# A change to a kernel

A Trainium2 kernel in raw Bass. Each change is traced through the code before it is run; then its result is given, and at the end why.

## The inputs

From the reference program:

~~~python
kernel_name = 'mk_seq_preln_d4_jaxref_r8_6b16f7'
~~~

The reference program's inputs, by name, type and shape:

~~~text
L0_attn_x: float32 [8, 512, 128]
L0_attn_Wq: float32 [128, 128]
L0_attn_Wk: float32 [128, 64]
L0_attn_Wv: float32 [128, 64]
L0_attn_memory: float32 [64, 64]
L0_attn_memory_norm: float32 [64]
L0_attn_memory_weight: float32 [1]
L0_ffn_gate_v: float32 [8, 128]
L0_ffn_gate_g: float32 [8]
L0_ffn_gate_b: float32 [8]
L0_ffn_w1_v: float32 [8, 512, 128]
L0_ffn_w1_g: float32 [8, 512]
L0_ffn_b1: float32 [8, 512]
L0_ffn_w2_v: float32 [8, 128, 512]
L0_ffn_w2_g: float32 [8, 128]
L0_ffn_b2: float32 [8, 128]
L1_attn_qK: float32 [128, 128]
L1_attn_qV: float32 [128, 128]
L1_attn_kK: float32 [128, 128]
L1_attn_kV: float32 [128, 128]
L1_attn_vK: float32 [128, 128]
L1_attn_vV: float32 [128, 128]
L1_attn_pK: float32 [128, 128]
L1_attn_pV: float32 [128, 128]
L1_attn_fK: float32 [512, 128]
L1_attn_fV: float32 [512, 128]
L1_ffn_Wg: float32 [128, 6]
L1_ffn_bg: float32 [6]
L1_ffn_W1: float32 [6, 128, 256]
L1_ffn_b1: float32 [6, 256]
L1_ffn_W2: float32 [6, 256, 128]
L1_ffn_b2: float32 [6, 128]
L2_attn_fw_in_w: float32 [512, 128]
L2_attn_fw_conv_w: float32 [256, 1, 4]
L2_attn_fw_conv_b: float32 [256]
L2_attn_fw_xproj_w: float32 [40, 256]
L2_attn_fw_dt_w: float32 [256, 8]
L2_attn_fw_dt_b: float32 [256]
L2_attn_fw_Alog: float32 [256, 16]
L2_attn_fw_Dp: float32 [256]
L2_attn_fw_out_w: float32 [128, 256]
L2_attn_bw_in_w: float32 [512, 128]
L2_attn_bw_conv_w: float32 [256, 1, 4]
L2_attn_bw_conv_b: float32 [256]
L2_attn_bw_xproj_w: float32 [40, 256]
L2_attn_bw_dt_w: float32 [256, 8]
L2_attn_bw_dt_b: float32 [256]
L2_attn_bw_Alog: float32 [256, 16]
L2_attn_bw_Dp: float32 [256]
L2_attn_bw_out_w: float32 [128, 256]
L2_attn_proj_w: float32 [128, 256]
L2_attn_proj_b: float32 [128]
L2_attn_ln_w: float32 [128]
L2_attn_ln_b: float32 [128]
L2_ffn_gate_W: float32 [128, 8]
L2_ffn_W1: float32 [8, 128, 64]
L2_ffn_b1: float32 [8, 64]
L2_ffn_W2: float32 [8, 64, 128]
L2_ffn_b2: float32 [8, 128]
L2_ffn_Ws1: float32 [128, 64]
L2_ffn_bs1: float32 [64]
L2_ffn_Ws2: float32 [64, 128]
L2_ffn_bs2: float32 [128]
L2_ffn_route_scale: float32 []
L3_attn_Wq: float32 [128, 128]
L3_attn_Wk: float32 [128, 128]
L3_attn_Wv: float32 [128, 128]
L3_ffn_gate_w: float32 [16, 128]
L3_ffn_expert_bias: float32 [16]
L3_ffn_w_gate: float32 [16, 128, 128]
L3_ffn_w_up: float32 [16, 128, 128]
L3_ffn_w_down: float32 [16, 128, 128]
L3_ffn_shared_gate_w: float32 [128, 128]
L3_ffn_shared_up_w: float32 [128, 128]
L3_ffn_shared_down_w: float32 [128, 128]
~~~

## The kernel

This version passes the check below. Parts that the changes do not touch are left out, as marked.

~~~python
from contextlib import ExitStack
import concourse.bass as bass
from concourse import mybir
F32 = mybir.dt.float32
BF16 = mybir.dt.bfloat16
ALU = mybir.AluOpType
ACT = mybir.ActivationFunctionType
AX = mybir.AxisListType
P = 128
NB = 8
L = 512
T = NB * L
NT = T // P
TC = L // P
# ... lines 15 to 23 left out
    def __init__(self, eng, sem, base=0):
        self.eng, self.sem, self.value = eng, sem, base
# ... lines 26 to 73 left out
def layer_norm(nc, S, src, dst, finish=None):
    call = S.ln_calls
# ... lines 76 to 80 left out
    base = NB * call
    with ExitStack() as ctx:
        sq = [ctx.enter_context(nc.sbuf_tensor(f"ln_sq{call}_{k}", [P, L], F32)) for k in range(2)]
        parts = ctx.enter_context(nc.sbuf_tensor(f"ln_parts{call}", [P, 96], F32))
        part = ctx.enter_context(nc.sbuf_tensor(f"ln_part{call}", [P, NT], BF16))
        rest = ctx.enter_context(nc.sbuf_tensor(f"ln_rest{call}", [P, NT], F32))
        rows = ctx.enter_context(nc.sbuf_tensor(f"ln_rows{call}", [96, P], BF16))
        std = ctx.enter_context(nc.sbuf_tensor(f"ln_std{call}", [P, NT], F32))
        v = ctx.enter_context(nc.sbuf_tensor(f"ln_v{call}", [P, NT], F32))
        rstd = ctx.enter_context(nc.sbuf_tensor(f"ln_rstd{call}", [P, NT], F32))
        mean = ctx.enter_context(nc.psum_tensor(f"ln_mean{call}", [P, 4, L], F32))
        spread = mean
        var = ctx.enter_context(nc.psum_tensor(f"ln_var{call}", [P, NT], F32))
        turned = ctx.enter_context(nc.psum_tensor(f"ln_turned{call}", [96, P], F32))
# ... lines 95 to 105 left out
        def _(pe):
# ... lines 107 to 127 left out
            pe.wait_ge(S.ln_rstd, call + 1)
            nc.tensor.transpose(turned[:, :], parts[:, :], S.ident[:, :]).then_inc(S.ln_turned, 1)
            pe.wait_ge(S.setup_step, 6)
            pe.wait_ge(S.ln_rows, call + 1)
# ... lines 132 to 138 left out
        def _(dve):
# ... lines 140 to 145 left out
            dve.wait_ge(S.ln_std, call + 1)
            chain = Chain(dve, S.ln_step, 8 * call)
# ... lines 148 to 160 left out
            dve.wait_ge(S.ln_turned, call + 1)
            nc.vector.tensor_copy(rows[:, :], turned[:, :]).then_inc(S.ln_rows, 1)
            with dve.Fori(0, NB) as c:
# ... lines 164 to 166 left out
                if finish is not None:
# ... lines 168 to 180 left out
        def _(pool):
            for buf in clears:
                nc.gpsimd.memset(buf[:, :], 0.0).then_inc(S.cleared, 1)
            if call == 0:
                build_selectors(nc, S, pool)
def gates(nc, S, f, h):
    E, EG, K, kind = f.E, f.EG, f.K, f.kind
    with ExitStack() as ctx:
# ... lines 189 to 207 left out
        def wide(col):
            return col[:, :].rearrange("p (t o) -> p t o", o=1).to_broadcast([P, NT, E])
# ... lines 210 to 212 left out
        def _(pe):
# ... lines 214 to 220 left out
            for c in range(NB):
                if c >= 2:
                    pe.wait_ge(f.turned_copied, c - 1)
                    if f.b2 is not None:
# ... lines 225 to 245 left out
        def _(dve):
# ... lines 247 to 253 left out
            elif kind == "sigmoid":
# ... lines 255 to 268 left out
            else:
                step(nc.vector.tensor_scalar(picked[:, :, :], rank[:, :, :], float(K), None, ALU.is_lt))
                if kind == "softmax":
                    step(nc.vector.tensor_reduce(top[:, :], key[:, :, :], AX.X, ALU.max))
                    nc.vector.tensor_tensor(score[:, :, :], key[:, :, :], wide(top),
# ... lines 274 to 280 left out
                step(nc.vector.tensor_tensor(gate[:, :, 0:E], picked[:, :, :], wide(total), ALU.mult))
# ... lines 282 to 291 left out
            if f.b2 is not None:
# ... lines 293 to 297 left out
def experts(nc, S, f, h):
    U, R, LAG = len(f.units), 4, 2
    gated = f.units[0].up is not None
# ... lines 301 to 308 left out
    with ExitStack() as ctx:
# ... lines 310 to 323 left out
        def _(pe):
            with pe.Fori(0, NB) as c:
                for step in range(U + LAG):
# ... lines 327 to 336 left out
                    if step >= LAG:
# ... lines 338 to 341 left out
                        nc.tensor.matmul(y[:, :], unit.w2, s[:, u % R, :], start=(u == 0),
                                         stop=(u == U - 1 and f.b2 is None)).then_inc(f.used, 1)
# ... lines 344 to 348 left out
                if f.b2 is not None:
# ... lines 350 to 352 left out
        def _(act):
            with act.Fori(0, NB) as c:
                for u, unit in enumerate(f.units):
# ... lines 356 to 358 left out
                    nc.scalar.activation(a[:, u % R, :], hid[:, slot, :], f.func,
                                         bias=unit.bias if unit.bias is not None else 0.0,
                                         scale=unit.scale if unit.scale is not None else 1.0).then_inc(f.activated, 1)
        @block.vector
        def _(dve):
# ... lines 364 to 374 left out
            with dve.Fori(0, NB) as c:
# ... lines 376 to 386 left out
                if f.b2 is not None:
                    dve.wait_ge(f.summed, c + 1)
                else:
                    dve.wait_ge(f.used, U * c + 2 * U)
                nc.vector.tensor_tensor(S.x[:, chunk(c)], S.x[:, chunk(c)], y[:, :], ALU.add).then_inc(f.added, 1)
def normalise_weights(nc, S, f):
    E, HT = f.E, 4
    with ExitStack() as ctx:
        sq = [ctx.enter_context(nc.sbuf_tensor(f"wn_sq{k}", [P, L], F32)) for k in range(2)]
        norm1 = ctx.enter_context(nc.sbuf_tensor("wn_norm1", [P, E * HT], F32))
        norm2 = ctx.enter_context(nc.sbuf_tensor("wn_norm2", [P, E * D], F32))
        normr = ctx.enter_context(nc.sbuf_tensor("wn_normr", [P, E], F32))
        ss1 = ctx.enter_context(nc.psum_tensor("wn_ss1", [P, L], F32))
        ss2 = ctx.enter_context(nc.psum_tensor("wn_ss2", [P, E * D], F32))
        ssr = ctx.enter_context(nc.psum_tensor("wn_ssr", [P, L], F32))
        block = ctx.enter_context(nc.Block())
        jobs = [f.w1[:, j * L:(j + 1) * L] for j in range(E)] + [f.w2[:, j * L:(j + 1) * L] for j in range(E)]
        @block.scalar
        def _(act):
            act.wait_ge(f.loaded, 16 * f.n_loads)
            for n, w in enumerate(jobs + [f.router]):
                if n >= 2:
                    act.wait_ge(f.wn_summed, n - 1)
                nc.scalar.activation(sq[n % 2][:, 0:w.shape[1]], w, ACT.Square).then_inc(f.wn_squared, 1)
            act.wait_ge(f.wn_summed, 2 * E + 1)
            nc.scalar.activation(norm1[:, :], ss1[:, 0:E * HT], ACT.Sqrt).then_inc(f.wn_rooted, 1)
            nc.scalar.activation(norm2[:, :], ss2[:, :], ACT.Sqrt).then_inc(f.wn_rooted, 1)
            nc.scalar.activation(normr[:, :], ssr[:, 0:E], ACT.Sqrt).then_inc(f.wn_rooted, 1)
        @block.tensor
        def _(pe):
            for n in range(2 * E + 1):
                pe.wait_ge(f.wn_squared, n + 1)
                if n < E:
                    for t in range(HT):
                        last = nc.tensor.matmul(ss1[:, n * HT + t:n * HT + t + 1], sq[n % 2][:, t * P:(t + 1) * P],
                                                S.ones[:, 0:1], start=True, stop=True)
                elif n < 2 * E:
                    e = n - E
                    for t in range(HT):
                        last = nc.tensor.matmul(ss2[:, e * D:(e + 1) * D], S.ones[:, :],
                                                sq[n % 2][:, t * D:(t + 1) * D], start=(t == 0), stop=(t == HT - 1))
                else:
                    last = nc.tensor.matmul(ssr[:, 0:E], S.ones[:, :], sq[n % 2][:, 0:E], start=True, stop=True)
                last.then_inc(f.wn_summed, 1)
        @block.vector
        def _(dve):
            step = Chain(dve, f.step)
            dve.wait_ge(f.wn_rooted, 3)
            for norm, gain in ((norm1, f.g1), (norm2, f.g2), (normr, f.router_gain)):
                step(nc.vector.tensor_scalar(norm[:, :], norm[:, :], 1e-12, None, ALU.max))
                step(nc.vector.reciprocal(norm[:, :], norm[:, :]))
                step(nc.vector.tensor_tensor(norm[:, :], norm[:, :], gain, ALU.mult))
            assert step.value == f.prep_steps - 1
            step(nc.vector.tensor_copy(f.scale1[:, :], norm1[:, :]))
            nc.vector.tensor_tensor(f.router, f.router, normr[:, :], ALU.mult).then_inc(f.prep_done, 1)
            w2 = f.w2[:, :].rearrange("p (e t d) -> p e t d", e=E, t=HT)
            nc.vector.tensor_tensor(w2, w2, norm2[:, :].rearrange("p (e o d) -> p e o d", e=E, o=1)
                                    .to_broadcast([P, E, HT, D]), ALU.mult).then_inc(f.prep_done, 1)
H, DH = 16, 8
ROWS = 9 * DH
MAX_AT = 96
MASKED = -1e30
BEHIND = 4
class Attention:
    pass
def new_attention(nc, S, name, KVH, causal):
    a = Attention()
    a.name, a.KVH, a.causal = name, KVH, causal
    a.scale = float(DH) ** -0.5
    a.q_rows = nc.dram_tensor(f"{name}_q_rows", (H, ROWS, T), BF16).ap()
    a.k_rows = nc.dram_tensor(f"{name}_k_rows", (KVH, ROWS, T), BF16).ap()
    a.v = nc.dram_tensor(f"{name}_v_rows", (T, KVH * DH), F32).ap()
    a.max_rows = nc.dram_tensor(f"{name}_max_rows", (2, 4, 12, L), BF16).ap()
    a.pv = nc.dram_tensor(f"{name}_pv_rows", (NB, 4, P, L), F32).ap()
    return a
def attention_semaphores(S):
    s, sem = State(), S.sem
    s.calls = 0
    s.stack = [[sem(f"at_stack{k}{g}") for g in range(4)] for k in range(2)]
    s.v_loaded = [sem("at_v0"), sem("at_v1")]
# ... lines 467 to 472 stand in the diff
    s.max_turned = sem("at_max_turned")
    s.max_parts = sem("at_max_parts")
    s.max_copied = sem("at_max_copied")
    s.max_step = sem("at_max_step")
    s.max_stored = sem("at_max_stored")
    s.max_loaded = [sem("at_max_l0"), sem("at_max_l1")]
    s.st_done = sem("at_st_done")
    s.exp_done = sem("at_exp_done")
    s.pv_done = sem("at_pv_done")
    s.evacuated = sem("at_evacuated")
    s.pv_stored = [sem("at_pv_s0"), sem("at_pv_s1")]
    s.step = sem("at_step")
    S.at = s
    S.setup_primes += [(s.maxed, 2), (s.exp_done, 2), (s.pv_done, 2), (s.evacuated, 2)]
def attend(nc, S, a):
    s, KVH, HK = S.at, a.KVH, H // a.KVH
    call = s.calls
    s.calls += 1
    with ExitStack() as ctx:
        def sb(name, shape, dt=F32):
            return ctx.enter_context(nc.sbuf_tensor(f"{a.name}_{name}", shape, dt))
        def ps(name, shape):
            return ctx.enter_context(nc.psum_tensor(f"{a.name}_{name}", shape, F32))
        q = [sb(f"q{k}", [P, H, L], BF16) for k in range(2)]
        kk = [sb(f"k{k}", [P, KVH, L], BF16) for k in range(2)]
        v_in = [sb(f"v_in{k}", [P, TC, KVH * DH]) for k in range(2)]
        v = [sb(f"v{k}", [P, TC, KVH, 32]) for k in range(2)]
        prob = [sb(f"prob{k}", [P, 4, 2 * L]) for k in range(2)]
        top = sb("top", [P, TC, H])
        max_rest = sb("max_rest", [P, TC, 4])
        max_part = sb("max_part", [P, TC, 4, 4], BF16)
        max_row = [sb(f"max_row{k}", [16, L], BF16) for k in range(2)]
        pv_sb = [sb(f"pv_sb{k}", [P, L]) for k in range(2)]
        if a.causal:
            mask_q = sb("mask_q", [P, P], BF16)
            mask_k = sb("mask_k", [P, P], BF16)
        st = ps("st", [P, 2, 2 * L])
        sc = ps("sc", [P, 2, L])
        pv = ps("pv", [P, 2, L])
        block = ctx.enter_context(nc.Block())
        if a.causal:
# ... lines 514 to 519 stand in the diff
            body(0, True, False, 0)
            body(1, True, True, 1)
            with eng.Fori(1, NB // 2) as i:
                for k in range(2):
                    body(2 * i + k, True, True, k)
            body(NB, False, True, 0)
        def waves(b, A, B):
            for w in range(8):
                if w < BEHIND:
                    yield w, (b - 1 if B else None), w + 8 - BEHIND, 1
                else:
                    yield w, (b if A else None), w - BEHIND, 0
        nB = call * NB
        @block.sync
# ... lines 534 to 540 stand in the diff
                alone(sp, S)
                sp.dma_start(q[k][0:ROWS, 4 * g:4 * g + 4, :],
                             a.q_rows[4 * g:4 * g + 4, :, chunk(b)].rearrange("h r n -> r h n")).then_inc(s.stack[k][g], 16)
                n = 4 // HK
                sp.dma_start(kk[k][0:ROWS, n * g:n * g + n, :],
                             a.k_rows[n * g:n * g + n, :, chunk(b)].rearrange("h r n -> r h n")).then_inc(s.stack[k][g], 16)
            def store(b, g):
                sp.wait_ge(s.evacuated, (nB + b) * 4 + g + 3)
                alone(sp, S)
                sp.dma_start(a.pv[bass.ds(b, 1), g].rearrange("o p n -> (o p) n"),
                             pv_sb[g % 2][:, :]).then_inc(s.pv_stored[g % 2], 16)
            def load_v(b, k, first=False):
                if not first:
                    sp.wait_ge(s.v_ready, nB + b - 1)
                alone(sp, S)
                sp.dma_start(v_in[k][:, :, :], a.v[chunk(b), :].rearrange("(t p) c -> p t c", p=P)
                             ).then_inc(s.v_loaded[k], 16)
            def body(b, A, B, k):
                first = isinstance(b, int) and b == 0
                last = isinstance(b, int) and b == NB - 1
                if A and not last:
                    for g in range(2):
                        load(b + 1, g, 1 - k, first=first)
                    load_v(b + 1, 1 - k, first=first)
                for g in range(1, 4):
                    if B:
                        store(b - 1, g)
                    if A and not last and g < 3:
                        load(b + 1, g + 1, 1 - k, first=first)
                if A:
                    store(b, 0)
# ... lines 572 to 577 stand in the diff
                for k in range(2):
                    body(2 * i + k, True, True, k)
            body(NB - 2, True, True, 0)
            body(NB - 1, True, True, 1)
            body(NB, False, True, 0)
            for k in range(2):
# ... lines 584 to 595 stand in the diff
            if a.causal:
                nc.gpsimd.memset(mask_q[:, :], 0.0).then_inc(s.step, 1)
                nc.gpsimd.memset(mask_k[:, :], 0.0).then_inc(s.step, 1)
                pool.wait_ge(s.step, 2 * call + 4)
                nc.gpsimd.affine_select(out=mask_q[:, :], in_=mask_q[:, :], compare_op=ALU.is_ge, fill=MASKED,
                                        base=0, pattern=[[-1, P]], channel_multiplier=1).then_inc(s.step, 1)
                nc.gpsimd.affine_select(out=mask_k[:, :], in_=mask_k[:, :], compare_op=ALU.is_ge, fill=MASKED,
                                        base=0, pattern=[[1, P]], channel_multiplier=-1).then_inc(s.step, 1)
            def split(b, g):
                most = top[:, :, 4 * g:4 * g + 4]
                pool.wait_ge(s.maxed, (nB + b) * 64 + 16 * g + 16 + 2)
                pool.wait_ge(s.max_turned, 4 * (nB + b) + g)
                alone(pool, S)
                chain = Chain(pool, s.max_step, 5 * (4 * (nB + b) + g) + call + 1)
                chain(nc.gpsimd.tensor_scalar(max_rest[:, :, :], most, -1.0, None, ALU.mult))
                alone(pool, S)
                chain(nc.gpsimd.tensor_copy(max_part[:, :, 0, :], max_rest[:, :, :]))
                alone(pool, S)
                chain(nc.gpsimd.tensor_tensor(max_rest[:, :, :], max_rest[:, :, :], max_part[:, :, 0, :], ALU.subtract))
                alone(pool, S)
                chain(nc.gpsimd.tensor_copy(max_part[:, :, 1, :], max_rest[:, :, :]))
                alone(pool, S)
                nc.gpsimd.tensor_tensor(max_part[:, :, 2, :], max_rest[:, :, :], max_part[:, :, 1, :], ALU.subtract
                                        ).then_inc(s.max_parts, 1)
                pool.sem_inc(s.max_step, 1)
            def body(b, A, B, k):
                if not A:
                    return
                pool.wait_ge(s.v_loaded[k], 16 * ((nB + b) // 2 + 1) if isinstance(b, int)
                             else 16 * (nB // 2) + 8 * (b - k) + 16)
                if not (isinstance(b, int) and b < 2):
                    pool.wait_ge(s.pv_done, (nB + b) * 8 - 6)
                alone(pool, S)
                nc.gpsimd.tensor_copy(v[k][:, :, :, 0:DH], v_in[k][:, :, :].rearrange("p t (h d) -> p t h d", d=DH)
                                      ).then_inc(s.v_ready, 1)
                for g in range(4):
                    split(b, g)
                    pool.wait_ge(s.max_copied, 4 * (nB + b) + g + 1)
                    alone(pool, S)
                    nc.gpsimd.dma_start(a.max_rows[k, g], max_row[g % 2][0:12, :]).then_inc(s.max_stored, 16)
                    pool.wait_ge(s.max_stored, 64 * (nB + b) + 16 * g + 16)
                    alone(pool, S)
                    nc.gpsimd.dma_start(q[k][MAX_AT:MAX_AT + 3, 4 * g:4 * g + 4, :].rearrange("r h n -> r (h n)"),
                                        a.max_rows[k, g].rearrange("(i h) n -> i (h n)", i=3)).then_inc(s.max_loaded[k], 16)
            steps(pool, body)
        @block.tensor
        def _(pe):
            if a.causal:
                pe.wait_ge(s.step, 2 * call + 6)
            def score_tile(b, n, t, k):
                pe.wait_ge(s.maxed, (nB + b) * 64 + 4 * n + t + 1)
                if t == 0 and n % 4 == 1 and not (isinstance(b, int) and b == 0 and call == 0 and n < 4):
                    pe.wait_ge(s.max_copied, 4 * (nB + b) + n // 4)
                if n % 4 == 0 and t == 0:
                    pe.wait_ge(s.stack[k][n // 4], 32 * ((nB + b) // 2 + 1) if isinstance(b, int)
                               else 16 * nB + 16 * (b - k) + 32)
                w = (t + 1) * P if a.causal else L
                last = nc.tensor.matmul(sc[:, t % 2, 0:w], q[k][0:MAX_AT, n, t * P:(t + 1) * P], kk[k][0:MAX_AT, n // HK, 0:w],
                                        start=True, stop=not a.causal)
                if a.causal:
                    last = nc.tensor.matmul(sc[:, t % 2, t * P:w], S.ident_b[:, :], mask_q[:, :], start=False, stop=True)
                last.then_inc(s.scored, 1)
            def scores_of_keys(bb, w, j, k):
                g, kp = w // 2, w % 2
                n = 4 * g + j
                if kp == 0 and j == 0:
                    pe.wait_ge(s.max_loaded[k], 64 * ((nB + bb) // 2) + 16 * g + 16 if isinstance(bb, int)
                               else 32 * nB + 32 * (bb - k) + 16 * g + 16)
                pe.wait_ge(s.exp_done, (nB + bb) * 32 + 4 * w + j + 1)
                for kt in range(2):
                    col, first, wide = SPAN[kp][kt]
                    key = (2 * kp + kt) * P
                    last = nc.tensor.matmul(st[:, j % 2, col:col + wide], kk[k][:, n // HK, key:key + P],
                                            q[k][:, n, first:first + wide], start=True, stop=not a.causal)
                    if a.causal:
# ... lines 671 to 692 stand in the diff
                pe.wait_ge(s.maxed, reduced)
                for t in range(TC):
                    last = nc.tensor.matmul(sc[0:16, 0, t * P:(t + 1) * P], max_part[:, t, :, :].rearrange("p i h -> p (i h)"),
                                            S.ident_b[:, :], start=True, stop=True)
                last.then_inc(s.max_turned, 1)
# ... lines 698 to 720 stand in the diff
                            if w > 0 and A:
                                turn(b, w // 2 - 1, (nB + b) * 64 + 8 * w + 2 + 1 + 2)
                            elif w == 0 and B:
                                turn(b - 1, 3, (nB + b) * 64 + (2 + 1 if A else 0) + 2)
            steps(pe, body)
        @block.scalar
        def _(act):
            def exps(bb, w):
                kp = w % 2
                act.wait_ge(s.pv_done, (nB + bb) * 8 + w + 1)
                for j in range(4):
                    act.wait_ge(s.st_done, (nB + bb) * 32 + 4 * w + j + 1)
                    nc.scalar.activation(prob[w % 2][:, j, 0:width(kp)], st[:, j % 2, 0:width(kp)], ACT.Exp,
                                         scale=a.scale).then_inc(s.exp_done, 1)
            def evacuate(bb, g):
                act.wait_ge(s.pv_done, (nB + bb) * 8 + 2 * g + 2 + 2)
                if not (isinstance(bb, int) and bb == 0 and call == 0 and g < 2):
                    act.wait_ge(s.pv_stored[g % 2], 32 * (nB + bb) + 16 * (g // 2))
                nc.scalar.activation(pv_sb[g % 2][:, :], pv[:, g % 2, :], ACT.Copy).then_inc(s.evacuated, 1)
            def body(b, A, B, k):
                for w, bb, wb, odd in waves(b, A, B):
                    if bb is not None:
                        exps(bb, wb)
                        if wb % 2 == 0 and wb > 0:
                            evacuate(bb, wb // 2 - 1)
                    if w == BEHIND and B:
                        evacuate(b - 1, 3)
            steps(act, body)
        @block.vector
        def _(dve):
            for k in range(2):
                for g in range(4):
                    n = KVH // 4
                    nc.vector.memset(kk[k][64:P, n * g:n * g + n, :], 1.0).then_inc(s.k_ready, 1)
            def copy_rows(b, g):
                dve.wait_ge(s.max_turned, 4 * (nB + b) + g + 1)
                if not (isinstance(b, int) and b == 0 and call == 0 and g < 2):
                    dve.wait_ge(s.max_stored, 16 * (4 * (nB + b) + g - 1))
                nc.vector.tensor_copy(max_row[g % 2][:, :], sc[0:16, 0, :]).then_inc(s.max_copied, 1)
            def body(b, A, B, k):
                if not A:
                    copy_rows(b - 1, 3)
                    return
                for n in range(H):
                    for t in range(TC):
                        w = (t + 1) * P if a.causal else L
                        dve.wait_ge(s.scored, (nB + b) * 64 + 4 * n + t + 1)
                        nc.vector.tensor_reduce(top[:, t, n:n + 1], sc[:, t % 2, 0:w], AX.X, ALU.max
                                                ).then_inc(s.maxed, 1)
                    if n % 4 == 0:
                        if n > 0:
                            copy_rows(b, n // 4 - 1)
                        elif B:
                            copy_rows(b - 1, 3)
            steps(dve, body)
def split3(chain, eng, src, rest, parts, between=lambda: None):
    chain(eng.tensor_copy(parts[:, 0, :], src))
    chain(eng.tensor_tensor(rest, src, parts[:, 0, :], ALU.subtract))
    between()
    chain(eng.tensor_copy(parts[:, 1, :], rest))
    return eng.tensor_tensor(parts[:, 2, :], rest, parts[:, 1, :], ALU.subtract)
def store_parts(sp, dst, c, parts, heads, of_q, sem):
    for i in range(3):
        for j in range(3):
            r = DH * (3 * i + j)
            sp.dma_start(dst[:, r:r + DH, chunk(c)], parts[:, i if of_q else j, :]).then_inc(sem, 16)
STORES = 16 * 19
def projection_semaphores(S):
    s, sem = State(), S.sem
    s.calls, s.q_steps = 0, 0
    s.h_copied = sem("pj_h")
    s.projected = sem("pj_projected")
    s.copied = sem("pj_copied")
    s.q_parts, s.k_parts = sem("pj_q_parts"), sem("pj_k_parts")
    s.q_step, s.k_step = sem("pj_q_step"), sem("pj_k_step")
    s.stored = [sem("pj_stored0"), sem("pj_stored1")]
    S.pj = s
    S.setup_primes += [(s.copied, 3), (s.q_parts, 2), (s.k_parts, 2), (s.stored[0], STORES), (s.stored[1], STORES)]
def layer0_project(nc, S, inp, a):
    s, sem = S.pj, S.sem
# ... lines 801 to 804 left out
    KV = a.KVH * DH
    with ExitStack() as ctx:
# ... lines 807 to 815 left out
        qp, kp = [sb(f"qp{k}", [P, 3, L], BF16) for k in range(2)], [sb(f"kp{k}", [KV, 3, L], BF16) for k in range(2)]
# ... lines 817 to 823 left out
        def _(sp):
# ... lines 825 to 833 left out
            with sp.Fori(0, NB // 2) as i:
                for k in range(2):
# ... lines 836 to 845 left out
                    store_parts(sp, a.k_rows, c, kp[k], a.KVH, False, s.stored[k])
# ... lines 847 to 897 left out
        def _(pool):
            with pool.Fori(0, NB // 2) as i:
                for k in range(2):
# ... lines 901 to 908 left out
                    split3(chain, nc.gpsimd, kf[k][:, :], k_rest[:, :], kp[k],
# ... lines 910 to 956 left out
def combine(nc, S, a, dst, weight=None):
    sem, nm = S.sem, a.name
# ... lines 959 to 961 left out
    with ExitStack() as ctx:
# ... lines 963 to 966 left out
        rows = a.pv.rearrange("b g (j r) n -> (b g j) r n", j=4)
# ... lines 968 to 991 left out
        def _(dve):
            dve.wait_ge(den_loaded, 16)
            nc.vector.reciprocal(den[:, :], den[:, :]).then_inc(inverse, 1)
            for b in range(NB):
# ... lines 996 to 998 left out
                if weight is None:
# ... lines 1000 to 1012 left out
    s, sem = State(), S.sem
# ... lines 1014 to 1026 left out
def pattention(nc, S, name, src, keys, values, groups, a=None, merge=None):
    s, pj = S.pt, S.pj
    call = s.calls
# ... lines 1030 to 1032 left out
    first = [sum(groups[:g]) for g in range(ng)]
    scale = float(D) ** -0.5
    c0, t0 = NB * call, NT * call
    if a is not None:
        pc, s0 = NB * pj.calls, 4 * STORES * pj.calls
        pj.calls += 1
    with ExitStack() as ctx:
# ... lines 1040 to 1044 left out
        prob = sb("prob", [P, 4, nt, P])
# ... lines 1046 to 1048 left out
        if a is not None:
            qf, kf, vf = ([sb(f"{n}f{k}", [P, L]) for k in range(2)] for n in "qkv")
            qp, kp = ([sb(f"{n}p{k}", [P, 3, L], BF16) for k in range(2)] for n in "qk")
# ... lines 1052 to 1058 left out
        if a is not None:
            @block.sync
            def _(sp):
                with sp.Fori(0, NB // 2) as i:
                    for k in range(2):
# ... lines 1064 to 1073 left out
                        store_parts(sp, a.k_rows, c, kp[k], a.KVH, False, pj.stored[k])
# ... lines 1075 to 1077 left out
        def _(pool):
# ... lines 1079 to 1082 left out
            def split_k(c, i, k):
# ... lines 1084 to 1087 left out
                split3(chain, nc.gpsimd, kf[k][:, :], k_rest[:, :], kp[k],
# ... lines 1089 to 1091 left out
            with pool.Fori(0, NB // 2 - 1) as i:
                for k in range(2):
                    copy_h(2 * i + 2 + k, k)
                    if a is not None:
                        split_k(2 * i + k, i, k)
            if a is not None:
# ... lines 1098 to 1100 left out
        def _(pe):
            if s.loaded_count:
                pe.wait_ge(s.loaded, s.loaded_count)
            with pe.Fori(0, NB // 2) as i:
                for u in range(10):
# ... lines 1106 to 1112 left out
                    if u >= 2:
# ... lines 1114 to 1116 left out
                        for n in range(nt):
                            last = nc.tensor.transpose(tp[:, v % 2, n * P:(n + 1) * P], prob[:, v % 4, n, :],
                                                       S.ident[:, :])
                        last.then_inc(s.turned, 1)
                        if v % 4 == 3:
# ... lines 1122 to 1124 left out
                            if a is not None:
# ... lines 1126 to 1143 left out
        def _(act):
            with act.Fori(0, NB // 2) as i:
                for u in range(10):
                    if u < 8:
                        act.wait_ge(s.negated, tile(i, u) + 1)
                        act.wait_ge(s.turned, tile(i, u) + 1)
                        for g in range(ng):
                            last = nc.scalar.activation(
                                prob[:, u % 4, first[g]:first[g] + groups[g], :],
                                sc[:, u % 2, first[g] * P:(first[g] + groups[g]) * P].rearrange("p (n m) -> p n m", m=P),
# ... lines 1154 to 1156 left out
                    if u >= 2:
# ... lines 1158 to 1165 left out
                        if v % 4 == 3 and a is not None:
# ... lines 1167 to 1177 left out
        def _(dve):
# ... lines 1179 to 1185 left out
            def norm(i, u):
# ... lines 1187 to 1189 left out
                for g in range(ng):
                    p = prob[:, u % 4, first[g]:first[g] + groups[g], :]
                    last = nc.vector.tensor_scalar(p, p, inv[:, u % 4, g:g + 1], None, ALU.mult)
                last.then_inc(s.normed, 1)
            with dve.Fori(0, NB // 2) as i:
                negate(i, 0)
                for u in range(8):
# ... lines 1197 to 1199 left out
                    if a is None and u == 7:
# ... lines 1201 to 1203 left out
                    if a is not None and u >= 6:
# ... lines 1205 to 1245 left out
def layer2_mamba(nc, S, inp):
    sem = S.sem
# ... lines 1248 to 1252 left out
    with ExitStack() as ctx:
# ... lines 1254 to 1257 left out
        with ExitStack() as inner:
# ... lines 1259 to 1337 left out
            def h_of(b, off=0, n=L):
                return S.h[:, bass.ds(b * L + off, n)]
# ... lines 1340 to 1395 left out
            def pe_unit(b, d, first, last_unit):
                U = 2 * b + d
                nb, nd = (b, 1) if d == 0 else (b + 1, 0)
                for n in range(STATES):
# ... lines 1400 to 1405 left out
                    elif not first:
                        pe_gate_sum(U - 1, 1 - d, STATES - LAG + n)
                    if n == 4 and not first:
                        nc.tensor.wait_ge(soft_read, 2 * U + 1)
                        pe_out(U - 1, 1 - d)
                    if n == 5 and not first and d == 0:
# ... lines 1412 to 1458 left out
            def act_unit(b, d, first, last_unit):
# ... lines 1460 to 1462 left out
                for n in range(STATES):
# ... lines 1464 to 1467 left out
                    if n == 6 and not first and d == 0:
# ... lines 1469 to 1534 left out
            def dve_unit(b, d, first, last_unit):
                U = 2 * b + d
                nd = 1 - d
                for n in range(STATES):
# ... lines 1539 to 1543 left out
                    if n == 2 and not first:
                        dve_gated(U - 1, nd)
                    if n == 4 and not first:
# ... lines 1547 to 1646 left out
def layer3_attention(nc, S, inp):
    sem = S.sem
    scale = float(D) ** -0.5
    with ExitStack() as ctx:
# ... lines 1651 to 1709 left out
        with ExitStack() as inner:
# ... lines 1711 to 1715 left out
            def over_batches(col, w):
                return col[:, 0:w].rearrange("p (o w) -> p o w", o=1).to_broadcast([P, NB, w])
# ... lines 1718 to 1791 left out
def new_mixture(S, name, kind, E, EG, K, func, units, factor=1.0, prep_steps=0):
    sem = S.sem
# ... lines 1794 to 1814 left out
    f.primes = [(s, units) for s in (f.activated, f.multiplied, f.scaled, f.used) if s is not None] + [(f.added, 1)]
# ... lines 1816 to 1822 left out
def load_b2(S, f, b2, src, E, shared=None):
    for part in range(3):
        load(S, f, b2[SELW * part:SELW * part + E, :], src)
        if shared is not None:
# ... lines 1827 to 1910 left out
def build(nc, inp, out, stages):
    S = State()
    with ExitStack() as ctx:
        def sb(name, shape, dt=F32):
            return ctx.enter_context(nc.sbuf_tensor(name, shape, dt))
        def sem(name):
            handle = nc.alloc_semaphore(name=name)
            handles.append(handle)
            return handle
        handles = []
        S.sem = sem
# ... lines 1922 to 1934 left out
        first = ExitStack()
        def sb_first(name, shape, dt=F32):
            return first.enter_context(nc.sbuf_tensor(name, shape, dt))
# ... lines 1938 to 1952 left out
        first.close()
# ... lines 1954 to 1971 left out
        last = ExitStack()
# ... lines 1973 to 2053 left out
~~~

## The check

Each version is built for the chip and then run in the instruction-level simulator with its race detector on. The run must end, and the outputs must be finite and agree with the reference within bounds. A version can fail by a data race, a semaphore race, a deadlock, NaN or inf, wrong values, a read of memory that it has not written, or a refusal by the build. The simulator fills memory that was never written with NaN and refuses most reads of bytes that still belong to an earlier tile.

## Change 1, to the kernel above

~~~diff
--- before.py
+++ after.py
@@ -467,6 +467,7 @@
     s.ready = sem("at_ready")
     s.q_ready = sem("at_q_ready")
     s.k_ready = sem("at_k_ready")
+    s.zeroed = sem("at_zeroed")
     s.v_ready = sem("at_v_ready")
     s.scored = sem("at_scored")
     s.maxed = sem("at_maxed")
@@ -514,6 +515,11 @@
             SPAN = [[(0, 0, L), (L, P, L - P)], [(0, 2 * P, 2 * P), (2 * P, 3 * P, P)]]
         else:
             SPAN = [[(0, 0, L), (L, 0, L)]] * 2
+        if a.causal:
+            PIECES = [[(0, 0, 2 * P), (0, 2 * P, 2 * P), (1, 0, P + P // 2), (1, P + P // 2, P + P // 2)],
+                      [(0, 0, P), (0, P, P), (1, 0, P)]]
+        else:
+            PIECES = [[(0, 0, 2 * P), (0, 2 * P, 2 * P), (1, 0, 2 * P), (1, 2 * P, 2 * P)]] * 2
         def width(kp):
             return sum(w for _, _, w in SPAN[kp])
         def steps(eng, body):
@@ -534,7 +540,8 @@
         def _(sp):
             def load(b, g, k, first=False):
                 if first:
-                    sp.wait_ge(s.q_ready, 8 * call + 4 * k + g + 1)
+                    if k == 0:
+                        sp.wait_ge(s.q_ready, 4 * call + g + 1)
                     sp.wait_ge(s.k_ready, 8 * call + 4 * k + g + 1)
                 else:
                     sp.wait_ge(s.st_done, (nB + b - 2) * 32 + 8 * g + 8)
@@ -572,6 +579,9 @@
             for g in range(4):
                 load(0, g, 0, first=True)
             load_v(0, 0, first=True)
+            for r in (ROWS, ROWS + 28):
+                sp.dma_start(q[1][r:r + 28, :, :], q[0][P - 28:P, :, :]).then_inc(s.zeroed, 16)
+            sp.wait_ge(s.zeroed, 32 * call + 32)
             body(0, True, False, 0)
             body(1, True, True, 1)
             with sp.Fori(1, NB // 2 - 1) as i:
@@ -584,12 +594,12 @@
                 sp.wait_ge(s.pv_stored[k], 16 * 2 * (nB + NB))
         @block.gpsimd
         def _(pool):
+            for g in range(4):
+                nc.gpsimd.memset(q[0][:, 4 * g:4 * g + 4, :], 0.0).then_inc(s.q_ready, 1)
+            nc.gpsimd.memset(max_part[:, :, :, :], 0.0).then_inc(s.max_step, 1)
             for k in range(2):
-                for g in range(4):
-                    nc.gpsimd.memset(q[k][:, 4 * g:4 * g + 4, :], 0.0).then_inc(s.q_ready, 1)
                 nc.gpsimd.memset(v[k][:, :, :, :], 0.0).then_inc(s.ready, 1)
             pool.wait_ge(s.ready, 2 * call + 2)
-            nc.gpsimd.memset(max_part[:, :, :, :], 0.0).then_inc(s.max_step, 1)
             pool.wait_ge(s.max_step, 5 * 4 * nB + call + 1)
             for k in range(2):
                 nc.gpsimd.memset(v[k][:, :, :, DH:DH + 1], 1.0).then_inc(s.step, 1)
@@ -671,22 +681,26 @@
                         last = nc.tensor.matmul(st[:, j % 2, col:col + P], S.ident_b[:, :], mask_k[:, :],
                                                 start=False, stop=True)
                 last.then_inc(s.st_done, 1)
-            def products(bb, w, k, kt):
+            def products(bb, w, k, piece):
                 g, kp = w // 2, w % 2
-                if kt == 0:
+                pieces = PIECES[kp]
+                if piece >= len(pieces):
+                    return
+                kt, off, wide = pieces[piece]
+                if piece == 0:
                     pe.wait_ge(s.exp_done, (nB + bb) * 32 + 4 * w + 4 + 2)
-                if kp == 0 and kt == 0:
-                    pe.wait_ge(s.evacuated, (nB + bb) * 4 + g + 1)
-                if w == 0 and kt == 0:
-                    pe.wait_ge(s.v_ready, nB + bb + 1)
-                col, first, wide = SPAN[kp][kt]
+                    if kp == 0:
+                        pe.wait_ge(s.evacuated, (nB + bb) * 4 + g + 1)
+                    if w == 0:
+                        pe.wait_ge(s.v_ready, nB + bb + 1)
+                col, first = SPAN[kp][kt][0] + off, SPAN[kp][kt][1] + off
                 for j in range(4):
-                    last = nc.tensor.matmul(pv[32 * j:32 * j + 32, g % 2, first:L],
+                    last = nc.tensor.matmul(pv[32 * j:32 * j + 32, g % 2, first:first + wide],
                                                 v[k][:, 2 * kp + kt, (4 * g + j) // HK, :],
-                                                prob[w % 2][:, j, col:col + wide], start=(kp == 0 and kt == 0),
+                                                prob[w % 2][:, j, col:col + wide], start=(kp == 0 and piece == 0),
                                                 stop=(kp == 1 and kt == 1), tile_position=(0, 32 * j),
                                                 skip_group_check=True)
-                if kt == 1:
+                if piece == len(pieces) - 1:
                     last.then_inc(s.pv_done, 1)
             def turn(b, g, reduced):
                 pe.wait_ge(s.max_parts, 4 * (nB + b) + g + 1)
@@ -698,23 +712,16 @@
             def body(b, A, B, k):
                 for w, bb, wb, odd in waves(b, A, B):
                     kb = k ^ odd
-                    def some_products(kt):
-                        if w == BEHIND:
-                            if B:
-                                products(b - 1, 7, k ^ 1, kt)
-                        elif bb is not None:
-                            products(bb, wb - 1, kb, kt)
                     for j in range(4):
                         if bb is not None:
                             scores_of_keys(bb, wb, j, kb)
-                        if j == 2 and w % 2 == 0:
-                            some_products(1)
                         if A:
                             score_tile(b, 2 * w + j // 2, 2 * j % 4, k)
-                        if j == 1:
-                            some_products(0)
-                        if j == 2 and w % 2 == 1:
-                            some_products(1)
+                        if w == BEHIND:
+                            if B:
+                                products(b - 1, 7, k ^ 1, j)
+                        elif bb is not None:
+                            products(bb, wb - 1, kb, j)
                         if A:
                             score_tile(b, 2 * w + j // 2, 2 * j % 4 + 1, k)
                         if j == 1 and w % 2 == 0:
~~~

### Trace

1. The diff, hunk by hunk.
   - A new semaphore `s.zeroed` ("at_zeroed").
   - A `PIECES` table of (kt, off, wide).
   - `load(first)`: `q_ready` is awaited only for `k == 0`, at `4 * call + g + 1`.
   - SP: two DMAs from `q[0][100:128]` into `q[1][72:100]` and `q[1][100:128]`, then a wait at `32 * call + 32`.
   - Pool: the memsets of `q[1]` are dropped, and the `max_part` memset moves ahead of the `ready` wait.
   - `products`: up to four pieces per wave into `pv`, with `start` on piece 0 of kp 0 and the `pv_done` increment on the last piece.
   - PE `body`: piece j is issued at j, between the two score tiles.

2. `q_ready` counts. Pool now increments 4 per call, for `q[0]` only. In call 0 the waits are 1, 2, 3, 4 for g = 0..3; in call 1 they are 5..8, and 4 remain from call 0. No prime on `q_ready` is printed in `attention_semaphores`. Waits and increments agree.

3. Are the DMA source bytes zero and final? `load(0, g, 0, first=True)` for g = 0..3 puts all four `q_ready` waits on SP before the copies, so all of `q[0]` is memset by then. Later writers of `q[0]` are the loads, rows 0:72, and the pool DMA, rows 96:99 (`MAX_AT:MAX_AT + 3`). Rows 100:128 are touched by neither, so loads in flight do not overlap the source. 28 + 28 rows from 72 reach exactly 128.

4. Who covers `q[1]` before its first read? Rows 72:128 come from the copies, rows 0:72 from `load(1, g, 1)`, rows 96:99 are later overwritten. SP waits for `zeroed`, 32 per call; two DMAs of 16 mean the full sum of both is needed, so no partial count passes. The loads into `q[1]` are issued after that wait. PE's first `q[1]` read in `score_tile(1, 0, 0, 1)` waits on `stack[1][0]`, which those loads raise. The pool DMA into `q[1][96:99]` follows `max_stored`, `max_copied`, `max_turned` and the scores of block 1, hence the same wait. `scores_of_keys` follows `max_loaded[1]`. All 128 rows are written and ordered. `kk[1]` keeps its `k_ready` wait.

5. Do the DMAs block anything or break a rule? They go SBUF to SBUF, partitions lead on both sides, same dtype, contiguous rows. The SP wait depends only on these two transfers, so it cannot cycle. They have no `alone` in front; its body is left out, but the printed `store_parts` DMAs also carry none, and no wait stands directly before the new ones.

6. `max_part` memset. `max_step` at call start is 20·nB + call, and the memset makes it +1. The wait `5 * 4 * nB + call + 1` still follows, before any `split`. The `ready` wait still precedes the memset of ones into `v`. The move changes no order that matters.

7. Coverage of `PIECES`. Causal kp 0: `SPAN` (0, 0, 512) is cut into columns 0:256 and 256:512. (512, 128, 384) is cut at off 0 (prob 512:704, pv 128:320) and off 192 (prob 704:896, pv 320:512). Kp 1: (0, 256, 256) gives pv 256:384 and 384:512; (256, 384, 128) gives pv 384:512. Non-causal: 256 + 256 for each kt. Every column occurs once per key tile, inside the span.

8. Is `start` on only the first 256 columns enough? `pv[:, g % 2, :]` is 512 fp32, one 2 KiB bank. The Trainium skill's PSUM page says a first matmul clears the written bits of the whole bank across the quadrants it writes, and that a later matmul without the flag overwrites where the bit is clear. Each j has its own 32-partition quadrant. Piece 0 clears the bank for quadrant j and sets columns 0:256; piece 1 finds 256:512 clear and overwrites; pieces 2 and 3 then find set bits and add. Stale sums of group g-2 do not survive. Kp 1 only adds. No other tensor lives in that bank: st takes four banks, sc two, pv two.

9. `pv_done` count. The last piece is index 3, or 2 for causal kp 1, where j = 3 returns early. One increment per wave, 8 per block, as before. It sits on the j = 3 matmul of the last piece; the skill's TensorE page states that matmuls complete in program order, so it covers all pieces.

10. Can the new positions deadlock? At slot wb, j = 0, piece 0 of wave wb-1 needs all exps of wave wb-1 (`4 * w + 4 + 2`, prime 2). Their st tiles were issued in the previous slot, and ACT's `pv_done` wait for them reaches only products of wave wb-3. Example: wb = 3 needs exps of wave 2, which need products of wave 0, issued in slot 1. Closed.

11. Last piece at j = 3. `scores_of_keys(wb, 3)` before it needs exps 0 and 1 of wave wb, whose `pv_done` wait reaches products of wave wb-2, finished in the prior slot. ACT's `evacuate(bb, wb // 2 - 1)` comes after all four exps of wave wb; besides that `pv_done` wait, those need only `st_done` up to j = 3, which PE issues ahead of the last piece, or in the causal case (last piece at j = 2) soon after it. No cycle.

12. The seam at w = 4. `products(b - 1, 7, k ^ 1, j)` runs beside `scores_of_keys(b, 0, j)`. The latter at j = 0 needs exps 0..2 of (b-1, 7); the piece needs the fourth, already fed. `exps(b, 0)` needs products through (b-1, 6), done at w = 3; `evacuate(b - 1, 3)` follows. At b = 0, B is false and nothing is issued; at b = NB, bb is None at w = 4 and the pieces still run.

13. The other waits of piece 0. `evacuated >= 4 * bb + g + 1` with prime 2 asks for group g-2, whose evacuation precedes the exps of wave 2g-1 on ACT. For g = 1 it is (b-1, 3), evacuated after `exps(b, 0)`, while the products of wave 2 stand at slot 7. `v_ready` for block b comes from pool's body b, whose `pv_done` wait needs only the products of block b-2. These waits remain nested under piece 0, ahead of every piece.

14. `turn`, `score_tile` and their `maxed` values keep their relative order: two tiles per j, then the turn at j = 1. One more semaphore is allocated; the total cannot be formed from the printed lines.

15. Forecast: no fault found. The riskiest new access is piece 1, which writes columns 256:512 without `start`; the bank-wide clear by piece 0 in the same quadrant closes it. The zero copy into `q[1]` is closed by the `zeroed` wait ahead of `load(1, ...)`. A pass is expected.

Verdict before the run: it passes the check (chance of passing: 88 in 100).

### Result

The version passed the check. It also gave the right result on a Trainium2 chip.

## Why change 1 passed

A near version produced NaN or inf:

~~~text
NonfiniteError: a1_den has 623 nonfinite elements, 0.95062255859375%
~~~

From that version to this one:

~~~diff
--- before.py
+++ after.py
@@ -698,5 +698,5 @@
                     last = nc.tensor.matmul(pv[32 * j:32 * j + 32, g % 2, first:first + wide],
                                                 v[k][:, 2 * kp + kt, (4 * g + j) // HK, :],
-                                                prob[w % 2][:, j, col:col + wide], start=(kp == 0 and kt == 0),
+                                                prob[w % 2][:, j, col:col + wide], start=(kp == 0 and piece == 0),
                                                 stop=(kp == 1 and kt == 1), tile_position=(0, 32 * j),
                                                 skip_group_check=True)
~~~

The riskiest place is two column pieces sharing one bank and one 32-partition quadrant. `pv[32 * j:32 * j + 32, g % 2, ...]` is 512 fp32, one 2 KiB bank. The deciding rule is the Trainium skill's PSUM page: a matmul with the first flag clears the written bits of the whole bank over its quadrants, not the data, and a later matmul without it overwrites where the bit is clear. `start=(kp == 0 and piece == 0)` flags piece 0 only, so piece 1 overwrites 256:512 and later pieces add.

The near version flagged `kp == 0 and kt == 0`, which holds for pieces 0 and 1. Piece 1 then cleared the bits of columns 0:256 after piece 0 had written them. The next product there overwrote the first key tile's sum: columns 128:256 in the causal case, all of 0:256 in the other.

The message names `a1_den`, and 623 of 65536 (16 heads by 4096 tokens) is its 0.9506 per cent. Likely the queries whose largest score lay in the lost tile kept only exponentials that underflowed, so the denominator was 0 and `nc.vector.reciprocal(den[:, :], den[:, :])` gave inf. The message does not show that intermediate step.

Before the change one matmul covered kt 0's whole width, so `kt == 0` flagged one matmul per quadrant.

The trace in hindsight. Step 8 decided it: it asked whether `start` on 256 columns is enough and closed it with the bank-wide clear, the same rule that the near version breaks. Its sequence recounts correctly, as do the waits of steps 10 to 13. Step 5 leans on the left-out body of `alone`, and the printed `store_parts` does not show what its callers do first. Step 14 could not form the semaphore total. The result settles both doubts for this kernel: the simulator reported no race and the build allotted the semaphore. The chip run gave the right result as well.

To carry over. When a matmul that opens a PSUM accumulation is split by columns within one bank and quadrant, and later matmuls still have to add to the earlier pieces, check that only the first piece issued there carries the start flag, because on trn2 the flag clears the written bits of the whole bank over that quadrant.
